# A change to a kernel

A Trainium2 kernel in raw Bass. Each change is traced through the code before it is run; then its result is given, and at the end why.

## The inputs

The reference program's inputs, by name, type and shape:

~~~text
x: float32 [8, 512, 512]
ctx_768: float32 [8, 512, 384]
L0_xattn_Wv: float32 [256, 512]
L0_xattn_bv: float32 [256]
L0_xattn_Wt: float32 [256, 384]
L0_xattn_bt: float32 [256]
L0_ffn_w1: float32 [2048, 512]
L0_ffn_conv_w: float32 [2048, 1, 3]
L0_ffn_conv_b: float32 [2048]
L0_ffn_w2: float32 [512, 2048]
L1_xattn_w_q: float32 [512, 512]
L1_xattn_b_q: float32 [512]
L1_xattn_w_k: float32 [384, 512]
L1_xattn_b_k: float32 [512]
L1_xattn_w_v: float32 [384, 512]
L1_xattn_b_v: float32 [512]
L1_xattn_w_o: float32 [512, 512]
L1_xattn_b_o: float32 [512]
L1_ffn_W_r: float32 [512, 512]
L1_ffn_W_k: float32 [512, 512]
L1_ffn_W_v: float32 [512, 512]
L1_ffn_mu_r: float32 [512]
L1_ffn_mu_k: float32 [512]
~~~

## The kernel

This version passes the check below. Parts that the changes do not touch are left out, as marked.

~~~python
from contextlib import ExitStack
import numpy as np
import concourse.bass as bass
from concourse import mybir
F32 = mybir.dt.float32
F16 = mybir.dt.float16
BF16 = mybir.dt.bfloat16
ALU = mybir.AluOpType
ACT = mybir.ActivationFunctionType
AX = mybir.AxisListType
P = 128
B, S, D = 8, 512, 512
DC, H0, F = 384, 256, 2048
NH, DH = 16, 32
TT = S // P
KD, KC, KH, KF = D // P, DC // P, H0 // P, F // P
NG = 4
EPS_LN = 1e-5
EPS_DEN = 1e-8
ROUND = 1.5 * 2.0 ** 23
# ... lines 21 to 23 left out
class Tally:
    def __init__(self, sem, per, by=1, base=0):
        self.sem, self.per, self.by, self.base = sem, per, by, base
    def count(self, b, k):
        return b * (self.per * self.by) + k * self.by + 1 + self.base
    def wait(self, eng, b, k):
        n = self.count(b, k)
        if isinstance(n, int) and n <= 1 + self.base:
            return
# ... lines 33 to 43 stand in the diff
        "cl p qkf qkh qkl vp V mx red mT mrow sc ex pv sum dn av rc an ab ah al o res bo part xf xh xl", 1) | each(
        "shq0 shk0 shq1 shk1 shq2 shk2 shq3 shk3 md0 md1 md2 md3", 1)
    m = each("hi lo raw", 0) | norm(1) | each("zf", 1 + TT) | each("zth ztl", TT) | each("zT0 zT1 zT2 zT3", 2 * 16) | each("part xf xh xl", 1 + KD) | each(
        "kp kf kk kh kl rp r vp y x out", 1)
    return dict(a=a, f=f, s=s, m=m)
AGAIN = (("s", "m0", "mv"), ("m", "zth", "w"), ("m", "ztl", "y"), ("m", "zT0", "add"), ("m", "zT1", "dot"),
         ("m", "zT2", "st"), ("m", "zT3", "z"))
def program(nc, x_d, ctx_d, wv_d, bv_d, wt_d, bt_d, w1_d, cw_d, cb_d, w2_d,
            wq_d, bq_d, wk_d, bk_d, wvv_d, bvv_d, wo_d, bo_d, wr_d, wkk_d, wvo_d, mur_d, muk_d, out_d):
    with ExitStack() as ctx:
        X = ctx.enter_context(nc.sbuf_tensor("X", [P, B * TT * D], F32))
        ident = ctx.enter_context(nc.sbuf_tensor("ident", [P, P], F32))
        ones = ctx.enter_context(nc.sbuf_tensor("ones", [P, P], F32))
        mhalf = ctx.enter_context(nc.sbuf_tensor("mhalf", [P, TT], F32))
        pairs = [ctx.enter_context(nc.psum_tensor(f"bank{i}", [P, 2, 512], F32)) for i in range(4)]
        banks = [pairs[i // 2][:, i % 2, :] for i in range(8)]
        def tile(b, q):
            return X[:, bass.ds(b * (TT * D) + q * D, D)]
        again = {(stage, name) for stage, name, _ in AGAIN}
        sems = {stage: {n: ctx.enter_context(nc.semaphore(f"{stage}_{n}")) for n in names if (stage, n) not in again}
                for stage, names in starts().items()}
        for stage, name, first in AGAIN:
            sems[stage][name] = sems["a"][first]
        env = dict(nc=nc, X=X, ident=ident, ones=ones, mhalf=mhalf, banks=banks, pairs=pairs, tile=tile, sems=sems)
# ... lines 68 to 74 stand in the diff
                   cf=cx[:, 0:2 * KC * S].bitcast(F32).rearrange("p (c s) -> p c s", s=S),
                   ch=rows_of(cx, 2 * KC, 3 * KC), cl=rows_of(cx, 3 * KC, 4 * KC),
                   z=env["wkv"][:, 0:2 * TT * D].bitcast(F32).rearrange("p (q d) -> p q d", d=D))
        with ExitStack() as ffn:
            raw = [ffn.enter_context(nc.sbuf_tensor(n, [P, k], F32))
                   for n, k in (("w1raw", KD * F + 4 * KH * S), ("w2raw", KD * F))]
            fm = lambda n, shape, dt=F32: ffn.enter_context(nc.sbuf_tensor("f_" + n, shape, dt))
            env.update(w1q=raw[0][:, 0:KD * F // 2].bitcast(F16), cb=fm("cb", [P, KF]), cwm=fm("cwm", [P, 3 * KF]),
                       am=fm("am", [P, TT]), s1=fm("s1", [P, TT]), rs1=fm("rs1", [P, TT]),
                       wm=fm("wm", [P, 2]), wr=fm("wr", [P, 2]), nround=fm("nround", [P, 1]), round_c=fm("round", [P, 1]))
            f_sem = lambda n: sems["f"][n]
            f_tally = lambda n, per: Tally(f_sem(n), per)
            env.update(f=dict(st=fm("st", [P, TT, 6]), mv=fm("mv", [P, TT, 2]), ve=fm("ve", [P, TT]),
                              rstd=fm("rstd", [P, TT]), z=env["z"]),
                       f_am=f_tally("am", 3), f_r1=f_tally("r1", TT), f_r2=f_tally("r2", TT))
# ... lines 90 to 97 stand in the diff
        if value:
            e.sem_inc(env["sems"][stage][n], value)
def norm_tools(env, a, sem, tally, load=None, parts=False):
    nc, X, tile = env["nc"], env["X"], env["tile"]
    st, mv, ve, rstd, z = a["st"], a["mv"], a["ve"], a["rstd"], a["z"]
    s_st, s_mv, s_ve, s_rstd, s_z, s_T = (tally(n, per) for n, per in
                                          (("st", TT), ("mv", TT), ("ve", 1), ("rstd", 1), ("z", TT), ("T", KD)))
    def stats(e, b, q):
        if load is not None and q == 0:
            load.wait(e, b, 1)
        e.bn_stats(st[:, q, :], tile(b, q)).then_inc(s_st.sem, 1)
    def moments(e, b):
        for q in range(TT):
            s_st.wait(e, b, q + 1)
            e.bn_aggr(mv[:, q, :], st[:, q, :]).then_inc(s_mv.sem, 1)
    def normalise(e, b, tiles=range(TT)):
        if 0 in tiles:
            s_rstd.wait(e, b, 1)
            s_T.wait(e, b, 0)
        for q in tiles:
            e.tensor_scalar(z[:, q, :], tile(b, q), mv[:, q, 0:1], rstd[:, q:q + 1],
                            ALU.subtract, ALU.mult).then_inc(s_z.sem, 1)
# ... lines 120 to 124 left out
    def pool(e, b):
        s_mv.wait(e, b, TT)
        s_z.wait(e, b, 0)
        e.tensor_scalar(ve[:, :], mv[:, :, 1], EPS_LN, None, ALU.add).then_inc(s_ve.sem, 1)
        s_ve.wait(e, b, 1)
        e.tensor_tensor(rstd[:, :], ve[:, :], env["mhalf"][:, :], ALU.pow).then_inc(s_rstd.sem, 1)
    def chunk(e, b, c, bank, src=None):
# ... lines 132 to 142 left out
def load_split(items, s_raw, s_hi, s_lo):
    def sync(e, which=range(len(items))):
        for n in which:
            src, stage, hi, lo = items[n]
            e.dma_start(stage.rearrange("p (c n) -> p c n", n=src.shape[2]), src).then_inc(s_raw[n], 16)
    def scalar(e, which=range(len(items))):
        for n in which:
            src, stage, hi, lo = items[n]
            e.wait_ge(s_raw[n], 16)
            e.activation(hi, stage, ACT.Copy, scale=WS).then_inc(s_hi, 1)
    def vector(e, which=range(len(items))):
        for n in which:
            src, stage, hi, lo = items[n]
            e.wait_ge(s_hi, n + 1)
            e.scalar_tensor_tensor(lo, stage, WS, hi, ALU.mult, ALU.subtract).then_inc(s_lo, 1)
# ... lines 158 to 161 left out
def cosine_attention(env, x_d, ctx_d, wv_d, bv_d, wt_d, bt_d, raw, w1_d, w2_d, cw_d, cb_d):
    nc, X, tile, banks, ident, ones = (env[k] for k in ("nc", "X", "tile", "banks", "ident", "ones"))
    with ExitStack() as ctx:
        sb = lambda n, shape, dt=F32: ctx.enter_context(nc.sbuf_tensor("a_" + n, shape, dt))
        sem = lambda n: env["sems"]["a"][n]
        a = dict(st=sb("st", [P, TT, 6]), mv=sb("mv", [P, TT, 2]), ve=sb("ve", [P, TT]), rstd=sb("rstd", [P, TT]),
                 z=env["z"])
        zh, zl, cf, ch, cl = (env[k] for k in ("zh", "zl", "cf", "ch", "cl"))
        wvh, wvl = sb("wvh", [P, KD * H0], F16), sb("wvl", [P, KD * H0], F16)
        wth, wtl = sb("wth", [P, KC * H0], F16), sb("wtl", [P, KC * H0], F16)
        bias = sb("bias", [P, 2 * KH])
        stage = raw[0][:, KD * F:]
        pf, sq = (stage[:, k * 2 * KH * S:(k + 1) * 2 * KH * S].rearrange("p (m s) -> p m s", s=S) for k in range(2))
        ph, pl = (env["rows_of"](env["wq"], k * 2 * KH, (k + 1) * 2 * KH) for k in range(2))
        nt, nmr = sb("nt", [P, S]), sb("nmr", [P, TT])
# ... lines 177 to 179 left out
        cw = sb("cw", [P, 3 * KF])
        am, s1, rs1, s_am, s_r1, s_r2 = (env[k] for k in ("am", "s1", "rs1", "f_am", "f_r1", "f_r2"))
        cb, cwm, wm, wr, w1q, nround, round_c = (env[k] for k in ("cb", "cwm", "wm", "wr", "w1q", "nround", "round_c"))
        PARTS = (4, 8)
        wsum, totals = sb("wsum", [P, sum(PARTS)]), sb("total", [P, 2])
        SUMS = {1: ((0, 0), (0, 1)), 2: ((0, 2), (0, 3)), 4: ((1, 0),), 5: ((1, 1), (1, 2)), 6: ((1, 3), (1, 4)),
                B - 1: ((1, 5), (1, 6), (1, 7))}
        QUANT, STATS_AT = {3: 0, 4: 1, 5: 2, 6: 3}, 3
# ... lines 188 to 193 stand in the diff
        s_ch, s_cl = tally("ch", 1), tally("cl", 1)
        s_proj, s_pf, s_sq = tally("proj", 2 * KH), tally("pf", 2 * KH), tally("sq", 2 * KH)
        s_ph, s_pl = tally("ph", 2 * KH), tally("pl", 2 * KH)
        s_norm, s_root, s_rec = tally("norm", 2), tally("root", 2), tally("rec", 2)
        s_nmr = tally("nmr", 2)
        s_wp, s_wm, s_wt = (sem(n) for n in ("wp", "wm", "wt"))
        s_dot, s_w, s_y, s_add = tally("dot", TT), tally("w", TT), tally("y", TT), tally("add", TT)
        order = [*range(KH, 2 * KH), *range(KH)]
        stats, moments, normalise, ln_p, chunk, ln_t, s_T, s_z, s_rstd = norm_tools(env, a, sem, tally, s_x, parts=True)
        f_stats, f_moments, f_normalise, f_ln_p, f_chunk, _, f_T, f_z, f_rstd = \
            env["f_norm"]
        ws, wa, wvec = load_split([
            (wt_d.rearrange("(c p) n -> p c n", p=P), stage[:, KD * H0:(KD + KC) * H0], wth[:, :], wtl[:, :]),
            (wv_d.rearrange("(c p) n -> p c n", p=P), stage[:, 0:KD * H0], wvh[:, :], wvl[:, :])],
            s_raw, s_hi, s_lo)
        def steps(e, step):
            for b in range(B):
                step(b, b == B - 1)
# ... lines 212 to 219 stand in the diff
            e.dma_start(bias[:, 0:KH], bv_d).then_inc(s_bias, 16)
            e.dma_start(bias[:, KH:2 * KH], bt_d).then_inc(s_bias, 16)
# ... lines 222 to 224 left out
            def body(b):
                s_x.wait(e, b, 0)
                e.dma_start(X[:, bass.ds(b * (TT * D), TT * D)].rearrange("p (q d) -> p q d", d=D),
                            x_d[bass.ds(b * S, S), :].rearrange("(q p) d -> p q d", p=P)).then_inc(s_x.sem, 16)
                s_cl.wait(e, b, 0)
                e.dma_start(cf[:, :, :], ctx_d[bass.ds(b * DC, DC), :].rearrange("(c p) s -> p c s", p=P))\
# ... lines 231 to 233 left out
        def _(e):
            e.memset(ident[:, :], 0.0).then_inc(s_const, 1)
            e.memset(ones[:, :], 1.0).then_inc(s_const, 1)
            e.memset(env["mhalf"][:, :], -0.5).then_inc(s_const, 1)
            e.wait_ge(s_const, 3)
            e.affine_select(out=ident[:, :], in_=ident[:, :], compare_op=ALU.not_equal, fill=1.0,
                            base=0, pattern=[[-1, P]], channel_multiplier=1).then_inc(s_const, 1)
            e.memset(nround[:, :], -ROUND).then_inc(s_const, 1)
            e.memset(round_c[:, :], ROUND).then_inc(s_const, 1)
            def context(b):
                s_ch.wait(e, b, 1)
                e.tensor_tensor(cl[:, :, :], cf[:, :, :], ch[:, :, :], ALU.subtract).then_inc(s_cl.sem, 1)
            def split(b, i):
                m = order[i]
                if i == 0:
# ... lines 249 to 256 stand in the diff
                s_rstd.wait(e, b, 1)
                e.tensor_tensor(nmr[:, :], mv[:, :, 0], rstd[:, :], ALU.mult).then_inc(s_nmr.sem, 1)
# ... lines 259 to 265 stand in the diff
                split(b, 1)
                if not last:
                    ln_p(e, b + 1)
                    centre(b + 1)
                split(b, 2)
                split(b, 3)
                if not last:
# ... lines 273 to 279 stand in the diff
            def high(b, c):
                s_proj.wait(e, b, 0)
                s_T.wait(e, b, c + 1)
                e.activation(zh[:, c, :], T[c][:, :], ACT.Copy).then_inc(s_zh.sem, 1)
            def project(b, i):
# ... lines 285 to 290 left out
                e.activation(pf[:, m, :], bank[:, :], ACT.Identity, bias=bias[:, m:m + 1], scale=1 / WS)\
# ... lines 292 to 296 left out
                e.activation(ph[:, m, :], pf[:, m, :], ACT.Copy).then_inc(s_ph.sem, 1)
# ... lines 298 to 300 left out
            def normalised(b, q):
                s_nmr.wait(e, b, 2)
                s_T.wait(e, b, 0)
                e.activation(z[:, q, :], tile(b, q), ACT.Identity, bias=nmr[:, q:q + 1], scale=rstd[:, q:q + 1])\
                    .then_inc(s_z.sem, 1)
            def context(b):
                s_cf.wait(e, b, 1)
                s_proj.wait(e, b, KH - 2 * KH)
                e.activation(ch[:, :, :], cf[:, :, :], ACT.Copy).then_inc(s_ch.sem, 1)
# ... lines 310 to 313 left out
            def root_v(b):
                s_norm.wait(e, b, 2)
# ... lines 316 to 326 stand in the diff
                e.activation(z[:, q, :], z[:, q, :], ACT.Copy, scale=s1[:, q:q + 1], bias=ROUND)\
                    .then_inc(s_r1.sem, 1)
# ... lines 329 to 335 stand in the diff
                e.activation(zh[:, c, :], T[c][:, :], ACT.Copy).then_inc(s_zh.sem, 1)
            e.wait_ge(s_const, 6)
            for n, (r, src) in enumerate(zip(raw, (w1_d, w2_d))):
                e.dma_start(r[:, 0:KD * F].rearrange("p (c n) -> p c n", n=src.shape[1]),
                            src.rearrange("(c p) n -> p c n", p=P)).then_inc(s_raw[n], 16)
            def step(b, last):
# ... lines 342 to 344 left out
                if not last:
                    context(b + 1)
                    normalised(b + 1, 0)
                    normalised(b + 1, 1)
# ... lines 349 to 364 left out
        def _(e):
            def low(b, c):
                s_zh.wait(e, b, c + 1)
                e.tensor_tensor(zl[:, c, :], T[c][:, :], zh[:, c, :], ALU.subtract).then_inc(s_zl.sem, 1)
# ... lines 369 to 387 left out
            def quantised(i):
                piece = raw[0][:, i * F:(i + 1) * F]
                e.wait_ge(s_ws, PARTS[0])
                e.tensor_scalar(piece, piece, wr[:, 0:1], 1.0, ALU.mult, ALU.min).then_inc(s_wt, 1)
                e.wait_ge(s_wt, 2 * i + 1)
                e.tensor_scalar(piece, piece, -1.0, ROUND, ALU.max, ALU.add).then_inc(s_wt, 1)
            def token_scales():
                f_z.wait(e, 0, TT)
                e.tensor_reduce(am[:, :], z[:, :, :], AX.X, ALU.max, apply_absolute_value=True).then_inc(s_am.sem, 1)
# ... lines 397 to 404 left out
            def low_f(c):
                s_zh.wait(e, B, c + 1)
                e.tensor_tensor(zl[:, c, :], T[c][:, :], zh[:, c, :], ALU.subtract).then_inc(s_zl.sem, 1)
# ... lines 408 to 417 left out
            def weight(b, q):
                s_y.wait(e, b, q - 1)
                e.tensor_scalar(w[:, q % 2, :], NT[:, :], rv[:, q:q + 1], 1.0 / EPS_DEN, ALU.mult, ALU.min)\
                    .then_inc(s_w.sem, 1)
            def weigh(b, q):
                s_w.wait(e, b, q + 1)
                s_dot.wait(e, b, q + 1)
                s_add.wait(e, b, max(q - 1, 0))
                e.tensor_tensor(y[:, q % 2, :], DB[q][:, :], w[:, q % 2, :], ALU.mult).then_inc(s_y.sem, 1)
            def tokens(b):
# ... lines 428 to 437 stand in the diff
                else:
                    s_T.wait(e, b, KD)
# ... lines 440 to 451 left out
                reciprocals(b)
                weight(b, 0)
# ... lines 454 to 468 stand in the diff
                        f_stats(e, 0, q)
                    f_moments(e, 0)
# ... lines 471 to 474 left out
        def _(e):
            e.wait_ge(s_const, 4)
            def project(b, i):
# ... lines 478 to 481 left out
                if i == KH:
                    s_zl.wait(e, b, KD)
                    if b == 0:
                        e.wait_ge(s_lo, 2)
                if i < 2:
                    s_y.wait(e, b, i - 1)
# ... lines 488 to 490 left out
                for c in range(k):
                    cols = slice(c * H0 + (m % KH) * P, c * H0 + (m % KH + 1) * P)
# ... lines 493 to 529 left out
            def total(i):
                e.wait_ge(s_ws, sum(PARTS) + 2 if i else PARTS[0] + 1)
                s_root.wait(e, B - 1 if i else 2, 2)
                e.matmul(NV[:, 8 + i:9 + i], ones[:, :], totals[:, i:i + 1], start=True, stop=True).then_inc(s_wp, 1)
            def transposed(b, c, prev=None):
# ... lines 535 to 539 left out
                if prev is not None and c < 2:
                    s_zl.wait(e, prev, c + 1)
                if prev is not None and c >= 2:
                    s_y.wait(e, prev, c - 1)
# ... lines 544 to 547 left out
            def step(b, last):
# ... lines 549 to 560 left out
                    dots_low(b, q)
                if last:
                    total(1)
# ... lines 564 to 570 stand in the diff
        sb = lambda n, shape, dt=F32: ctx.enter_context(nc.sbuf_tensor("f_" + n, shape, dt))
        sem = lambda n: env["sems"]["f"][n]
        tally = lambda n, per, by=1: Tally(sem(n), per, by)
        z, mv, rstd = (env["f"][k] for k in ("z", "mv", "rstd"))
        am, s1, rs1, s_am, s_r1, s_r2 = (env[k] for k in ("am", "s1", "rs1", "f_am", "f_r1", "f_r2"))
        w1q, cb, cwm, wm, wr, nround, round_c = (env[k] for k in ("w1q", "cb", "cwm", "wm", "wr", "nround", "round_c"))
        w2q = sb("w2q", [P, KF * D], F16)
        w1raw, w2raw = raw
        NG, NQ = 8, 8
        pairs = w1raw[:, KD * F // 2:].rearrange("p (j s i) -> p j s i", s=S, i=2)
# ... lines 581 to 583 left out
        zz, wq, wkv, cf, ch = (env[k] for k in ("zz", "wq", "wkv", "cf", "ch"))
        zh = lambda odd, c: (zz, wq)[odd][:, c * S:(c + 1) * S]
        zl = lambda odd, c: (zz, wq)[odd][:, (KD + c) * S:(KD + c + 1) * S]
        raw_q = w1q[:, 0:2 * KD * D].bitcast(F32)
        raw_k = w1q[:, 2 * KD * D:2 * (KD + KC) * D].bitcast(F32)
        next_h = (wq[:, 0:KD * D], wkv[:, 0:KC * D])
        next_l = (wq[:, KD * D:2 * KD * D], wkv[:, KC * D:2 * KC * D])
        nmr = sb("nmr", [P, TT])
# ... lines 592 to 608 left out
        HB, AB, OB = banks[0:3], banks[3], banks[4:8]
        NHB = len(HB)
        s_wd, s_ws, s_wt, s_wq, s_c = (sem(n) for n in ("wd", "ws", "wt", "wq", "c"))
        s_zh, s_zl = tally("zh", KD), tally("zl", KD)
        s_h, s_y, s_c1, s_g = (tally(n, KF) for n in ("h", "y", "c1", "g"))
# ... lines 614 to 620 left out
        s_tm = sem("tm")
        stats, moments, normalise, ln_p, chunk, ln_t, s_T, s_z, s_rstd = env["f_norm"]
# ... lines 623 to 639 left out
        def slot(e, b, r):
            if r < NQ:
                s_l2.wait(e, b - 1, r + NQ + 1 if r + NQ + 1 < KF else s_l2.per)
# ... lines 643 to 651 left out
            step(B - 1, 1, True, True, False, False, True)
        block = ctx.enter_context(nc.Block())
        @block.sync
# ... lines 655 to 660 stand in the diff
            e.wait_ge(s_wd, 32)
            s_g.wait(e, B - 1, KF)
            s_pk.wait(e, B - 1, s_pk.per)
            e.dma_start(cf, ctx_d[0:DC, :].rearrange("(c p) s -> p c s", p=P)).then_inc(s_wd, 16)
        @block.gpsimd
        def _(e):
# ... lines 667 to 673 left out
            def tap(b, odd, j):
                s_t.wait(e, b, nsplit(j + 1))
                s_c1.wait(e, b, j + 1)
                o = y[j % NY][:, 0:S - 1]
                e.tensor_tensor(o, o, t[:, (nsplit(j) + odd) % NTP, 0:S - 1], ALU.add).then_inc(s_c3.sem, 1)
            def centre(b):
                s_rstd.wait(e, b, 1)
                e.tensor_tensor(nmr[:, :], mv[:, :, 0], rstd[:, :], ALU.mult).then_inc(s_nmr.sem, 1)
                s_nmr.wait(e, b, 1)
                e.tensor_scalar(nmr[:, :], nmr[:, :], -1.0, None, ALU.mult).then_inc(s_nmr.sem, 1)
            def step(b, odd, has_a, has_c, ahead, ahead2, extra=False):
                for j in range(KF):
                    if has_c:
                        for r in in_step(lambda r: SCALED[r] - KF, j):
                            scaled(b - 2, odd, r)
                    if has_a:
                        for r in in_step(lambda r: SCALED[r], j):
                            scaled(b - 1, 1 - odd, r)
                    if ahead2 and j == 9:
                        ln_p(e, b + 2)
                        centre(b + 2)
                    if j not in DIRECT:
                        tap(b, odd, j)
            ln_p(e, 1)
            centre(1)
# ... lines 699 to 704 stand in the diff
                s_h.wait(e, b - 1, 0)
                s_T.wait(e, b, c + 1)
                e.activation(zh(odd, c), bank[:, :], ACT.Copy).then_inc(s_zh.sem, 1)
            def middle(b, odd, j):
                s_g.wait(e, b, j - NY + 1)
                s_h.wait(e, b, j + 1)
                e.activation(y[j % NY], hb(odd, j), ACT.Identity, bias=cb[:, j:j + 1],
                             scale=cwm[:, 3 * j + 1:3 * j + 2]).then_inc(s_y.sem, 1)
            def late(b, odd, j):
                p = nsplit(j)
                s_c3.wait(e, b, p + 1 - NTP if odd or p >= NTP else min(p - 1, 0))
                e.activation(t[:, (p + odd) % NTP, 0:S - 1], hb(odd, j)[:, 1:S], ACT.Copy,
                             scale=cwm[:, 3 * j + 2:3 * j + 3]).then_inc(s_t.sem, 1)
            def silu(b, odd, j, reused):
                if j in DIRECT:
                    s_c1.wait(e, b, j + 1)
# ... lines 721 to 728 left out
            def whole(b, odd, r):
                slot(e, b, r)
                s_u.wait(e, b, r + 1)
                e.activation(gq[:, r % NQ, :], g(odd, ORDER[r]), ACT.Copy, bias=RAISE).then_inc(s_ga.sem, 1)
# ... lines 733 to 736 left out
            def normalised(b, q):
                s_nmr.wait(e, b, 2)
                s_T.wait(e, b, 0)
                e.activation(z[:, q, :], tile(b, q), ACT.Identity, bias=nmr[:, q:q + 1], scale=rstd[:, q:q + 1])\
                    .then_inc(s_z.sem, 1)
# ... lines 742 to 804 left out
        def _(e):
            def ratio(i):
                piece = w2raw[:, i * F:(i + 1) * F]
                e.tensor_scalar(piece, piece, wr[:, 1:2], 1.0, ALU.mult, ALU.min).then_inc(s_wt, 1)
            def ternary(i):
                piece = w2raw[:, i * F:(i + 1) * F]
# ... lines 811 to 841 left out
            def largest(b, odd, k):
# ... lines 843 to 849 left out
                src = others if odd and k == 0 else pairs
# ... lines 851 to 935 left out
        def _(e):
            def linear1(b, odd, j):
                if j == 0:
                    s_zl.wait(e, b, KD)
                s_c1.wait(e, b, j + 1 - NHB if odd or j >= NHB else min(j - 1, 0))
                for c in range(KD):
                    cols = slice(c * F + j * P, c * F + (j + 1) * P)
                    e.matmul(hb(odd, j), w1q[:, cols], zh(odd, c), start=(c == 0), stop=False)
                    last = e.matmul(hb(odd, j), w1q[:, cols], zl(odd, c), start=False, stop=(c == KD - 1))
                last.then_inc(s_h.sem, 1)
            def maxima(b):
                s_pk.wait(e, b, s_pk.per)
# ... lines 948 to 965 left out
            def linear2(b, r, split=False):
                if r == 0:
                    s_res.wait(e, b, 0)
                    if split:
                        s_zl.wait(e, b + 2, KD)
# ... lines 971 to 973 left out
            def transposed(b, c, has_c, extra):
# ... lines 975 to 977 left out
                elif has_c:
                    s_res.wait(e, b - 3, c)
# ... lines 980 to 986 stand in the diff
                    if has_a:
                        for r in in_step(lambda r: SECOND[r], j):
                            linear2(b - 1, r, ahead or extra)
                    if not has_a and j == 15:
                        e.wait_ge(s_wq, 1)
                        s_zl.wait(e, b + 1, 1)
                        for i in range(KF):
                            last = e.matmul(AB[:, :], ident16[:, :], w2q[:, i * D:(i + 1) * D],
                                            start=(i == 0), stop=(i == KF - 1))
                        last.then_inc(s_ws, 1)
                    if has_a and j == 4:
                        if not has_c:
                            e.wait_ge(s_wq, 2)
                        maxima(b - 1)
                    if has_a and j == 7:
# ... lines 1002 to 1009 left out
            for r in range(13, KF):
                linear2(B - 2, r)
            spread(B - 1)
            s_res.wait(e, B - 1, 0)
            unshift()
# ... lines 1015 to 1021 stand in the diff
    Q_AT = ((-1, -1, 1, 3), (-1, -1, 1, 3), (0, 1, 2, 3), (0, 1, 2, 3))
    K_AT = ((3, 5, 7), (5, 7, 7), (7, 7.5, 11), (3, 3.5, 5))
# ... lines 1024 to 1035 left out
    with ExitStack() as ctx:
        sb = lambda n, shape, dt=F32: ctx.enter_context(nc.sbuf_tensor("s_" + n, shape, dt))
        sem = lambda n: env["sems"]["s"][n]
        tally = lambda n, per, by=1: Tally(sem(n), per, by)
        z = sb("z", [P, TT, D])
        a = dict(st=sb("st", [P, TT, 6]), mv=sb("mv", [P, TT, 2]), ve=sb("ve", [P, TT]), rstd=sb("rstd", [P, TT]),
                 z=z)
        zz, cx, wq, wkv, mu, omu = (env[k] for k in ("zz", "cx", "wq", "wkv", "mu", "omu"))
        rows_of, zh, zl, cf, ch, cl = (env[k] for k in ("rows_of", "zh", "zl", "cf", "ch", "cl"))
        qkh = (rows_of(cx, 4 * KC, 4 * KC + 2), sb("qkh", [P, 2, S], F16))
        qkl = rows_of(cx, 4 * KC + 2, 4 * KC + 4)
# ... lines 1047 to 1053 stand in the diff
        mx, mrow = sb("mx", [P, 4, TT]), sb("mrow", [4 * TT, P], F16)
        E = sb("E", [P, 12, S])
        AT = sb("AT", [P, 2, S])
# ... lines 1057 to 1065 left out
        MX, MAXED, NUM, DEN, R6, R7 = banks[0:4], pairs[0:2], banks[4], banks[5], banks[6], banks[7]
# ... lines 1067 to 1069 left out
        s_hi, s_lo, s_b, s_c = (sem(n) for n in ("hi", "lo", "b", "c"))
        s_raw = [sem(f"raw{i}") for i in range(4)]
        s_cf = tally("cf", 1, 16)
        s_zh, s_zl, s_ch, s_cl = tally("zh", KD), tally("zl", KD), tally("ch", KC), tally("cl", 1)
        s_p, s_qkf, s_qkh, s_qkl = (tally(n, 2 * NG) for n in ("p", "qkf", "qkh", "qkl"))
        s_vp, s_V = tally("vp", NG), tally("V", NG)
        s_sh = [[tally(f"sh{n}{m}", NSH, 16) for n in "qk"] for m in range(NG)]
        s_mx, s_red = tally("mx", TT * NG), tally("red", 2 * TT * NG)
        s_m0 = Tally(sem("m0"), TT, 1, B * TT)
# ... lines 1079 to 1085 stand in the diff
        s_part, s_xf, s_xh, s_xl = (tally(n, 2 * KD) for n in ("part", "xf", "xh", "xl"))
        norm_env = dict(env, tile=lambda b, q: tile(0 if isinstance(b, int) and b == B else b, q))
        stats, moments, normalise, ln_p, chunk, ln_t, s_T, s_z, s_rstd = norm_tools(norm_env, a, sem, tally, parts=True)
        es = E[:, :, :].rearrange("p u s -> p (u s)")
        ws, wa, wvec = load_split([(d.rearrange("(c p) n -> p c n", p=P), st[:, o:o + k * D], wh[n][:, :], wl[n][:, :])
                                   for n, k, d, st, o in (("v", KC, wv_d, es, 0), ("o", KD, wo_d, es, SLOT[2] * S))],
# ... lines 1092 to 1110 left out
        def stack(e, b, m, w, which=range(12)):
# ... lines 1112 to 1115 left out
            dst = (QA, KA)[w]
# ... lines 1117 to 1124 left out
        def _(e):
            def context(b):
                s_cl.wait(e, b, 0)
                e.dma_start(cf[:, :, :], (ctx_d[bass.ds(b * DC, DC), :]).rearrange("(c p) s -> p c s", p=P))\
                    .then_inc(s_cf.sem, 16)
# ... lines 1130 to 1134 left out
            def step(b, m, first, last):
                proj, nxt, div, late = what(b, m, first, last)
                if m == 0 and not last:
                    context(b + 1)
# ... lines 1139 to 1142 left out
                if proj:
                    stack(e, *proj, 0)
                if last and m == 2:
                    e.wait_ge(s_sc.sem, s_sc.count(b, 16 * 2))
# ... lines 1147 to 1154 stand in the diff
            for dst, src in ((bv, bv_d), (bo, bo_d)):
                e.dma_start(dst[:, :], src).then_inc(s_raw[3], 16)
            ws(e, (1,))
            stack(e, 0, 1, 0)
            stack(e, 0, 1, 1)
            e.dma_start(mu[:, 0:KD], muk_d).then_inc(s_raw[2], 16)
            e.dma_start(mu[:, KD:2 * KD], mur_d).then_inc(s_raw[2], 16)
            steps(step, e)
            for k in range(2):
                e.wait_ge(s_sc.sem, s_sc.count(B - 1, 16 * (NG - 1 + k)))
                e.dma_start(raw_r[:, k * HALF:(k + 1) * HALF].rearrange("p (c n) -> p c n", n=D),
                            wr_d[k * KD // 2 * P:(k + 1) * KD // 2 * P, :].rearrange("(c p) n -> p c n", p=P))\
                    .then_inc(s_raw[(3, 0)[k]], 16)
        @block.gpsimd
        def _(e):
            def context(b):
                s_ch.wait(e, b, KC)
                e.tensor_tensor(cl[:, :, :], cf[:, :, :], ch[:, :, :], ALU.subtract).then_inc(s_cl.sem, 1)
            def low(b, m, w, f=qkf[:, :]):
                s_sh[(m - 1) % NG][w].wait(e, b, NSH if m else 0)
                s_qkh.wait(e, b, 2 * m + w + 1)
                e.tensor_tensor(qkl[:, w, :], f, qkh[m % 2][:, w, :], ALU.subtract).then_inc(s_qkl.sem, 1)
            def summed(b, m, p, i):
# ... lines 1178 to 1180 left out
                e.tensor_tensor(into, into, other, ALU.add).then_inc(s_sum.sem, 1)
            def divided(b, m):
                s_o.wait(e, b, 0)
                s_ah.wait(e, b, m + 1)
                e.tensor_tensor(atl[:, m, :], AT[:, m % 2, :], ath[:, m, :], ALU.subtract).then_inc(s_al.sem, 1)
            def mixed(i):
# ... lines 1187 to 1190 left out
                e.tensor_tensor(xl[:, i, :], xf[i % 3], xh[:, i, :], ALU.subtract).then_inc(s_xl.sem, 1)
            def step(b, m, first, last):
                proj, nxt, div, late = what(b, m, first, last)
# ... lines 1194 to 1212 left out
                if last and m == 1:
# ... lines 1214 to 1216 left out
                    e.tensor_scalar(omu[:, :], mu[:, :], -1.0, 1.0, ALU.mult, ALU.add).then_inc(s_c, 1)
# ... lines 1218 to 1224 left out
                    mixed(0)
                    mixed(1)
# ... lines 1227 to 1233 stand in the diff
            e.memset(KA[MROW:MROW + 1, 0, :, :], MS).then_inc(s_c, 1)
            e.wait_ge(s_c, 1)
# ... lines 1236 to 1244 left out
            for q in range(TT):
                e.wait_ge(s_ah.sem, s_ah.count(B - 1, NG) + q)
                cols = slice(q * P, (q + 1) * P)
# ... lines 1248 to 1250 left out
        def _(e):
            def high(b, c, bank):
                s_p.wait(e, b, -1)
                s_T.wait(e, b, c + 1)
                e.activation(zh[:, c, :], bank[:, :], ACT.Copy).then_inc(s_zh.sem, 1)
            def context(b, c):
                s_cf.wait(e, b, 1)
                s_vp.wait(e, b, 0)
                e.activation(ch[:, c, :], cf[:, c, :], ACT.Copy).then_inc(s_ch.sem, 1)
            def queries(b, m, w, bank=None, f=None):
                if f is None:
                    s_qkl.wait(e, b, 2 * m + w)
                    f = qkf[:, :]
                s_p.wait(e, b, 2 * m + w + 1)
                e.activation(f, (bank or (R7 if w else banks[q_bank(m)]))[:, :], ACT.Identity, bias=(bq, bk)[w][:, m:m + 1],
                             scale=1 / WS).then_inc(s_qkf.sem, 1)
                s_sh[(m - 2) % NG][w].wait(e, b, NSH if m >= 2 else 0)
                s_mx.wait(e, b, TT * (m - 1))
                s_qkf.wait(e, b, 2 * m + w + 1)
                e.activation(qkh[m % 2][:, w, :], f, ACT.Copy).then_inc(s_qkh.sem, 1)
# ... lines 1271 to 1321 left out
            def step(b, m, first, last):
                proj, nxt, div, late = what(b, m, first, last)
# ... lines 1324 to 1346 left out
                for u in range(UNITS):
# ... lines 1348 to 1364 left out
                    if proj and u == 3:
                        queries(*proj, 0)
                    if late and u == 7 and m == 1:
                        divided(*late)
                    if proj and u == (11 if m == 2 else 7):
                        queries(*proj, 1)
# ... lines 1371 to 1374 left out
                    if late and u == 11 and (m == 0 or m == 3 and not last):
                        divided(*late)
# ... lines 1377 to 1383 stand in the diff
            queries(0, 1, 0, R6)
            queries(0, 1, 1)
# ... lines 1386 to 1389 left out
            for q in range(TT):
                cols = slice(q * P, (q + 1) * P)
                e.wait_ge(s_an.sem, s_an.count(B - 1, NG) + q)
                e.activation(AT[:, 1, cols], AT[:, 1, cols], ACT.Identity, bias=bv[:, NG - 1:NG]).then_inc(s_ab.sem, 1)
                e.wait_ge(s_ab.sem, s_ab.count(B - 1, NG) + q)
                e.activation(ath[:, NG - 1, cols], AT[:, 1, cols], ACT.Copy).then_inc(s_ah.sem, 1)
# ... lines 1396 to 1398 left out
            e.activation(mixed_h[1][0][:, HALF:], raw_r[:, HALF:], ACT.Copy, scale=WS).then_inc(s_hi, 1)
        @block.vector
        def _(e):
            def low(b, c, bank):
                s_zh.wait(e, b, c + 1)
                e.tensor_tensor(zl[:, c, :], bank[:, :], zh[:, c, :], ALU.subtract)\
                    .then_inc(s_zl.sem, 1)
            def maxima(b, m, q):
                s_mT.wait(e, b, m)
                s_mx.wait(e, b, TT * m + q + 1)
                for i in range(2):
                    e.tensor_reduce(mx[:, 2 * i:2 * i + 2, q], MAXED[i][:, :, :], AX.X, ALU.max).then_inc(s_red.sem, 1)
            def reciprocals(b, m, i, n):
                s_dn.wait(e, b, 8 * (m + 1))
                e.reciprocal(DEN[:, i * n:(i + 1) * n], DEN[:, i * n:(i + 1) * n]).then_inc(s_rc.sem, 1)
            def divide(b, m):
                s_av.wait(e, b, m + 1)
# ... lines 1416 to 1429 left out
            def step(b, m, first, last):
                proj, nxt, div, late = what(b, m, first, last)
# ... lines 1432 to 1479 left out
            for i in range(TT):
                cols = slice(i * P, (i + 1) * P)
# ... lines 1482 to 1490 left out
        def _(e):
# ... lines 1492 to 1499 left out
            def queries(b, m, w, c, bank=None):
                bank = bank or (7 if w else q_bank(m))
                n, k, xh, xl = (("q", KD, zh, zl), ("k", KC, ch, cl))[w]
                if c == 0:
                    if m == 0:
                        (s_zl, s_cl)[w].wait(e, b, (KD, 1)[w])
                    if bank in reader:
                        take(bank)
                    reader[bank] = (s_qkf, b, 2 * m + w + 1)
                cols = lambda x: lambda c: x[n][:, c * D + m * P:c * D + (m + 1) * P]
                last = product(banks[bank][:, :], cols(wh), cols(wl), lambda c: xh[:, c, :], lambda c: xl[:, c, :], c, k)
                if c == k - 1:
                    last.then_inc(s_p.sem, 1)
            def values(b, m, t, i=None):
                begin = i is not None
# ... lines 1515 to 1519 left out
                cols = lambda x: lambda c: x["v"][:, c * D + m * P:c * D + (m + 1) * P]
# ... lines 1521 to 1570 left out
            def output(b, q, c, i=6, end=False):
# ... lines 1572 to 1583 left out
                cols = lambda x: lambda c: x["o"][:, c * D:(c + 1) * D]
# ... lines 1585 to 1587 left out
            def step(b, m, first, last):
                proj, nxt, div, late = what(b, m, first, last)
# ... lines 1590 to 1635 left out
            def begin(m, w):
                for c in range((KD, KC)[w]):
                    queries(0, m, w, c, 6 + w)
            def first_maxima(q, i):
                s_red.wait(e, 0, max(2 * q + i - 1, 0))
                for h in range(2 * i, 2 * i + 2):
# ... lines 1642 to 1648 stand in the diff
            first_maxima(0, 0)
            first_maxima(0, 1)
            begin(1, 1)
# ... lines 1652 to 1667 left out
            for h in range(4):
                e.matmul(DEN[h * DH:(h + 1) * DH, :], ones[:, 0:DH], E[:, SLOT[3] + h, :], start=False, stop=True)\
                    .then_inc(s_dn.sem, 1)
# ... lines 1671 to 1673 left out
def channel_mix(env, wvo_d, out_d):
    nc, X, tile, banks, ident = (env[k] for k in ("nc", "X", "tile", "banks", "ident"))
    with ExitStack() as ctx:
        sb = lambda n, shape, dt=F32: ctx.enter_context(nc.sbuf_tensor("m_" + n, shape, dt))
        sem = lambda n: env["sems"]["m"][n]
        tally = lambda n, per, by=1: Tally(sem(n), per, by)
        a = dict(st=sb("st", [P, TT, 6]), mv=sb("mv", [P, TT, 2]), ve=sb("ve", [P, TT]), rstd=sb("rstd", [P, TT]),
                 z=sb("z", [P, TT, D]))
        zz, cx, wq, wkv, mu, omu = (env[k] for k in ("zz", "cx", "wq", "wkv", "mu", "omu"))
# ... lines 1683 to 1696 left out
        s_raw = [sem("raw")]
# ... lines 1698 to 1702 left out
        s_rp, s_r, s_vp, s_y, s_x = (tally(n, TT) for n in ("rp", "r", "vp", "y", "x"))
        s_out = tally("out", 1, 16)
        stats, moments, _, ln_p, _, _, _, s_z, s_rstd = norm_tools(env, a, sem, tally, parts=True)
        ws, wa, wvec = load_split([(wvo_d.rearrange("(c p) n -> p c n", p=P), stage[:, :], wh[2], wl[2])], s_raw, s_hi, s_lo)
        block = ctx.enter_context(nc.Block())
        @block.sync
        def _(e):
# ... lines 1710 to 1716 left out
            def transposed(b):
                for q in range(TT):
                    cols = slice(q * P, (q + 1) * P)
# ... lines 1720 to 1732 left out
        def _(e):
# ... lines 1734 to 1742 left out
            def joined(b, q):
# ... lines 1744 to 1746 left out
                cols = slice(q * P, (q + 1) * P)
# ... lines 1748 to 1823 left out
        def _(e):
# ... lines 1825 to 1830 left out
            def normalise(b, q):
                s_rstd.wait(e, b, 1)
                e.tensor_scalar(z[:, q, :], tile(b, q), mv[:, q, 0:1], rstd[:, q:q + 1],
                                ALU.subtract, ALU.mult).then_inc(s_z.sem, 1)
# ... lines 1835 to 1843 left out
            def add(b, q):
                s_y.wait(e, b, q + 1)
                e.tensor_tensor(tile(b, q), tile(b, q), y[:, q % 2, :], ALU.add).then_inc(s_x.sem, 1)
# ... lines 1847 to 1876 left out
        def _(e):
# ... lines 1878 to 1883 left out
            def keys(b):
                for m in range(KD):
# ... lines 1886 to 1888 left out
                    cols = lambda w: lambda c: w[:, c * D + m * P:c * D + (m + 1) * P]
# ... lines 1890 to 1950 left out
~~~

## The check

Each version is built for the chip and then run in the instruction-level simulator with its race detector on. The run must end, and the outputs must be finite and agree with the reference within bounds. A version can fail by a data race, a semaphore race, a deadlock, NaN or inf, wrong values, a read of memory that it has not written, or a refusal by the build. The simulator fills memory that was never written with NaN and refuses most reads of bytes that still belong to an earlier tile.

## Change 1, to the kernel above

~~~diff
--- before.py
+++ after.py
@@ -33,11 +33,12 @@
         eng.wait_ge(self.sem, n)
         if not isinstance(n, int) and eng.engine in (mybir.EngineType.Pool, mybir.EngineType.DVE, mybir.EngineType.SP):
             eng.nop(nofuse=True)
+BEGUN = 2
 def starts():
     each = lambda names, value: {n: value for n in names.split()}
     norm = lambda batch: each("st mv z", 1 + batch * TT) | each("ve rstd", 1 + batch) | each("T", 1 + batch * KD)
     a = each("hi lo bias const ws wp wm wt raw0 raw1", 0) | norm(0) | each(
-        "x cf zh zl ch cl proj pf sq ph pl norm root rec nmr dot w y add", 1)
+        "x cf zh zl ch cl proj pf sq ph pl norm root rec dot w y add", 1) | each("nmr", 3)
     f = each("wd ws wt wq c tm", 0) | norm(0) | each("am r1 r2", 1) | each(
         "h y c1 g t c3 pk c2 aT am2 rs2 bc s2b u gq ga l2 res", 1) | each("nmr", 3) | each("zh zl", 1 + KD)
     s = each("hi lo b c raw0 raw1 raw2 raw3 m0", 0) | norm(1) | each("zh zl", 1 + KD) | each("ch", 1 + KC) | each("cf", 17) | each(
@@ -68,7 +69,8 @@
         sm = lambda n, shape, dt=F32: ctx.enter_context(nc.sbuf_tensor("sm_" + n, shape, dt))
         env.update(zz=sm("zz", [P, 2 * KD * (S + 1)], F16), cx=sm("cx", [P, 4 * KD * S], F16),
                    wq=sm("wq", [P, 2 * KD * D], F16), wkv=sm("wkv", [P, 4 * KC * D], F16),
-                   mu=sm("mu", [P, 2 * KD]), omu=sm("omu", [P, 2 * KD]))
+                   mu=sm("mu", [P, 2 * KD]), omu=sm("omu", [P, 2 * KD]),
+                   bq=sm("bq", [P, D // P]), bk=sm("bk", [P, D // P]))
         rows_of = lambda x, lo, hi: x[:, lo * S:hi * S].rearrange("p (c s) -> p c s", s=S)
         zz, cx = env["zz"], env["cx"]
         env.update(rows_of=rows_of, zh=rows_of(zz, 0, KD), zl=rows_of(zz, KD, 2 * KD),
@@ -90,8 +92,8 @@
             f_tile = lambda b, q: tile(0 if isinstance(b, int) and b == B else b, q)
             env.update(f_norm=norm_tools(dict(env, tile=f_tile), env["f"], f_sem, f_tally, parts=True))
             cosine_attention(env, x_d, ctx_d, wv_d, bv_d, wt_d, bt_d, raw, w1_d, w2_d, cw_d, cb_d)
-            ternary_ffn(env, raw, w2_d, ctx_d, wq_d, wk_d)
-        softmax_attention(env, ctx_d, bq_d, bk_d, wvv_d, bvv_d, wo_d, bo_d, wr_d, wkk_d, mur_d, muk_d)
+            ternary_ffn(env, raw, w2_d, ctx_d, wq_d, wk_d, bq_d, bk_d)
+        softmax_attention(env, ctx_d, wvv_d, bvv_d, wo_d, bo_d, wr_d, wkk_d, mur_d, muk_d)
         channel_mix(env, wvo_d, out_d)
 def credit(e, env, stage):
     for n, value in starts()[stage].items():
@@ -188,6 +190,7 @@
         T, PB, NT, NV, DB = banks[0:2] + banks[6:8], banks[2:4], banks[4], banks[5], banks[6:8] + banks[2:4]
         tally = lambda n, per, by=1: Tally(sem(n), per, by)
         s_x, s_cf = tally("x", 1, 16), tally("cf", 1, 16)
+        s_first = [env["sems"]["s"][n] for n in ("sum", "dn", "av")] + [s_x.sem]
         s_hi, s_lo, s_bias, s_const, s_ws = (sem(n) for n in ("hi", "lo", "bias", "const", "ws"))
         s_raw, LOADED = [sem(f"raw{i}") for i in range(2)], 32
         s_zh, s_zl = tally("zh", KD), tally("zl", KD)
@@ -212,8 +215,8 @@
         block = ctx.enter_context(nc.Block())
         @block.sync
         def _(e):
-            e.dma_start(X[:, 0:TT * D].rearrange("p (q d) -> p q d", d=D),
-                        x_d[0:S, :].rearrange("(q p) d -> p q d", p=P)).then_inc(s_x.sem, 16)
+            for q in range(TT):
+                e.dma_start(X[:, q * D:(q + 1) * D], x_d[q * P:(q + 1) * P, :]).then_inc(s_first[q], 16)
             e.dma_start(cf[:, :, :], ctx_d[0:DC, :].rearrange("(c p) s -> p c s", p=P)).then_inc(s_cf.sem, 16)
             ws(e)
             credit(e, env, "a")
@@ -249,8 +252,8 @@
                     s_dot.wait(e, b, 0)
                 s_ph.wait(e, b, i + 1)
                 e.tensor_tensor(pl[:, m, :], pf[:, m, :], ph[:, m, :], ALU.subtract).then_inc(s_pl.sem, 1)
-            def add(b):
-                for q in range(TT):
+            def add(b, last):
+                for q in range(TT - 1 if last else TT):
                     s_y.wait(e, b, q + 1)
                     e.tensor_tensor(tile(b, q), tile(b, q), y[:, q % 2, :], ALU.add).then_inc(s_add.sem, 1)
             def centre(b):
@@ -259,7 +262,6 @@
                 s_nmr.wait(e, b, 1)
                 e.tensor_scalar(nmr[:, :], nmr[:, :], -1.0, None, ALU.mult).then_inc(s_nmr.sem, 1)
             ln_p(e, 0)
-            centre(0)
             context(0)
             def step(b, last):
                 split(b, 0)
@@ -273,7 +275,7 @@
                     context(b + 1)
                 if b == STATS_AT + 1:
                     f_ln_p(e, 0)
-                add(b)
+                add(b, last)
             steps(e, step)
         @block.scalar
         def _(e):
@@ -316,11 +318,9 @@
                 e.activation(nv[:, :], NV[:, 0:TT], ACT.Sqrt).then_inc(s_root.sem, 1)
             context(0)
             wa(e, (0,))
-            for q in range(TT):
-                normalised(0, q)
-            wa(e, (1,))
             for c in range(KD):
                 high(0, c)
+            wa(e, (1,))
             e.wait_ge(s_bias, 64)
             def rescaled(q):
                 s_am.wait(e, 0, 3)
@@ -329,7 +329,7 @@
             def settled(i):
                 e.wait_ge(s_wt, 2 * (i + 1))
                 piece = slice(i * F, (i + 1) * F)
-                e.activation(w1q[:, piece], raw[0][:, piece], ACT.Copy, bias=-ROUND)
+                e.activation(w1q[:, piece], raw[0][:, piece], ACT.Copy, bias=-ROUND).then_inc(s_const, 1)
             def high_f(c):
                 s_proj.wait(e, B, 0)
                 f_T.wait(e, 0, c + 1)
@@ -428,10 +428,18 @@
                 for q in range(TT):
                     stats(e, b, q)
                 moments(e, b)
-            tokens(0)
-            wvec(e)
+            for q in range(TT):
+                if q < TT - 1:
+                    e.wait_ge(s_first[q], 16)
+                else:
+                    s_x.wait(e, 0, 1)
+                e.bn_stats(a["st"][:, q, :], tile(0, q)).then_inc(sem("st"), 1)
+            moments(e, 0)
+            normalise(e, 0)
+            wvec(e, (0,))
             for c in range(KD):
                 low(0, c)
+            wvec(e, (1,))
             def step(b, last):
                 if not last:
                     tokens(b + 1)
@@ -454,15 +462,19 @@
                 weight(b, 1)
                 weigh(b, 0)
                 weigh(b, 1)
+                if last:
+                    for c in range(KD):
+                        low_f(c)
                 weight(b, 2)
                 weight(b, 3)
                 weigh(b, 2)
                 weigh(b, 3)
-                for c in range(KD):
-                    if not last:
+                if last:
+                    s_y.wait(e, b, TT)
+                    e.tensor_tensor(tile(b, TT - 1), tile(b, TT - 1), y[:, 1, :], ALU.add).then_inc(s_add.sem, 1)
+                else:
+                    for c in range(KD):
                         low(b + 1, c)
-                    else:
-                        low_f(c)
                 if b == STATS_AT:
                     s_add.wait(e, 0, TT)
                     for q in range(TT):
@@ -564,7 +576,15 @@
                 for c in range(KD):
                     transposed(b + 1, c, b)
             steps(e, step)
-def ternary_ffn(env, raw, w2_d, ctx_d, wq_d, wk_d):
+            s_zl.wait(e, B, KD)
+            e.wait_ge(s_const, 6 + KD)
+            for j in range(BEGUN):
+                for c in range(KD):
+                    cols = slice(c * F + j * P, c * F + (j + 1) * P)
+                    e.matmul(banks[j][:, :], w1q[:, cols], zh[:, c, :], start=(c == 0), stop=False)
+                    last = e.matmul(banks[j][:, :], w1q[:, cols], zl[:, c, :], start=False, stop=(c == KD - 1))
+                last.then_inc(env["sems"]["f"]["h"], 1)
+def ternary_ffn(env, raw, w2_d, ctx_d, wq_d, wk_d, bq_d, bk_d):
     nc, X, banks, ident, ones = (env[k] for k in ("nc", "X", "banks", "ident", "ones"))
     tile = lambda b, q: env["tile"](0 if isinstance(b, int) and b == B else b, q)
     with ExitStack() as ctx:
@@ -655,6 +675,8 @@
         def _(e):
             credit(e, env, "s")
             credit(e, env, "m")
+            for name, src in (("bq", bq_d), ("bk", bk_d)):
+                e.dma_start(env[name][:, :], src).then_inc(env["sems"]["s"]["b"], 16)
             s_h.wait(e, B - 1, KF)
             for r, d in ((raw_q, wq_d), (raw_k, wk_d)):
                 e.dma_start(r.rearrange("p (c n) -> p c n", n=D), d.rearrange("(c p) n -> p c n", p=P)).then_inc(s_wd, 16)
@@ -699,6 +721,8 @@
             steps(e, step)
             for r in (12, 13, 14, 15):
                 scaled(B - 2, 0, r)
+            e.wait_ge(s_wq, 5)
+            e.tensor_tensor(env["cl"][:, :, :], cf[:, :, :], ch[:, :, :], ALU.subtract).then_inc(env["sems"]["s"]["cl"], 1)
         @block.scalar
         def _(e):
             def high(b, odd, c, bank):
@@ -980,7 +1004,8 @@
                 chunk(e, b, c, zbank(c))
             def step(b, odd, has_a, has_c, ahead, ahead2, extra=False):
                 for j in range(KF):
-                    linear1(b, odd, j)
+                    if has_a or j >= BEGUN:
+                        linear1(b, odd, j)
                     if has_c:
                         for r in in_step(lambda r: SECOND[r] - KF, j):
                             linear2(b - 2, r)
@@ -1015,7 +1040,16 @@
             for r in range(KF):
                 e.wait_ge(s_ga.sem, s_ga.count(B - 1, r + 1))
                 products(r)
-def softmax_attention(env, ctx_d, bq_d, bk_d, wv_d, bv_d, wo_d, bo_d, wr_d, wkk_d, mur_d, muk_d):
+            s_zl.wait(e, B, KD)
+            s_c1.wait(e, B - 1, KF)
+            e.wait_ge(s_tm, KF + 1)
+            for c in range(KD):
+                cols = slice(c * D, c * D + P)
+                e.matmul(HB[0][:, :], next_h[0][:, cols], zh(0, c), start=(c == 0), stop=False)
+                e.matmul(HB[0][:, :], next_h[0][:, cols], zl(0, c), start=False, stop=False)
+                last = e.matmul(HB[0][:, :], next_l[0][:, cols], zh(0, c), start=False, stop=(c == KD - 1))
+            last.then_inc(env["sems"]["s"]["p"], 1)
+def softmax_attention(env, ctx_d, wv_d, bv_d, wo_d, bo_d, wr_d, wkk_d, mur_d, muk_d):
     nc, X, tile, banks, pairs, ident, ones = (env[k] for k in ("nc", "X", "tile", "banks", "pairs", "ident", "ones"))
     UNITS = 4 * TT
     NSH = 12
@@ -1047,7 +1081,7 @@
         part_w = lambda x, k, i: x[:, i * k * D:(i + 1) * k * D]
         wh = dict(q=part_w(wq, KD, 0), k=part_w(wkv, KC, 0), v=part_w(wkv, KC, 2), o=sb("woh", [P, KD * D], F16)[:, :])
         wl = dict(q=part_w(wq, KD, 1), k=part_w(wkv, KC, 1), v=part_w(wkv, KC, 3), o=sb("wol", [P, KD * D], F16)[:, :])
-        bq, bk, bv, bo = sb("bq", [P, NG]), sb("bk", [P, NG]), sb("bv", [P, NG]), sb("bo", [P, D])
+        bq, bk, bv, bo = env["bq"], env["bk"], sb("bv", [P, NG]), sb("bo", [P, D])
         qkf = sb("qkf", [P, S])
         QA, KA = sb("QA", [P, NG, 4, S], F16), sb("KA", [P, NG, 4, S], F16)
         V = sb("V", [P, NG, TT, 4 * DH])
@@ -1079,7 +1113,7 @@
         s_mT, s_mrow = tally("mT", NG), tally("mrow", NG)
         s_md = [tally(f"md{m}", 1, 16) for m in range(NG)]
         s_sc, s_ex, s_pv = tally("sc", 16 * NG), tally("ex", 16 * NG), tally("pv", 16 * NG)
-        s_sum, s_dn, s_av = tally("sum", 4 * NG), tally("dn", 8 * NG), tally("av", NG)
+        s_sum, s_dn, s_av = (Tally(sem(n), per, 1, 16) for n, per in (("sum", 4 * NG), ("dn", 8 * NG), ("av", NG)))
         s_rc, s_an = tally("rc", 2 * NG), tally("an", NG)
         s_ab, s_ah, s_al = (tally(n, NG) for n in ("ab", "ah", "al"))
         s_o, s_res, s_bo = tally("o", TT), tally("res", TT), tally("bo", TT)
@@ -1147,8 +1181,6 @@
                     e.wait_ge(s_raw[2], 32)
                     e.dma_start(raw_k.rearrange("p (c n) -> p c n", n=D), wkk_d.rearrange("(c p) n -> p c n", p=P))\
                         .then_inc(s_raw[2], 16)
-            for dst, src in ((bq, bq_d), (bk, bk_d)):
-                e.dma_start(dst[:, :], src).then_inc(s_b, 16)
             ws(e, (0,))
             stack(e, 0, 0, 0)
             stack(e, 0, 0, 1, range(7, 12))
@@ -1227,7 +1259,6 @@
                 e.tensor_tensor(tile(b, m), tile(b, m), bo[:, :], ALU.add).then_inc(s_bo.sem, 1)
                 if last and m == 3:
                     divided(b, 2)
-            context(0)
             low(0, 0, 0)
             low(0, 0, 1, AT[:, 0, :])
             s_qkl.wait(e, 0, 2)
@@ -1377,7 +1408,7 @@
                 if last and m == 3:
                     divided(b, 2)
             e.wait_ge(s_b, 32)
-            queries(0, 0, 0, R6)
+            queries(0, 0, 0, banks[0])
             wa(e, (0,))
             queries(0, 0, 1, R7, AT[:, 0, :])
             stack(e, 0, 0, 1, range(7))
@@ -1642,7 +1673,6 @@
                     head = slice(h * DH, (h + 1) * DH)
                     last = e.matmul(MX[h][:, :], qkh[0][head, 0, q * P:(q + 1) * P], qkh[0][head, 1, :], start=True, stop=True)
                 last.then_inc((s_m0, s_mx)[i].sem, 1)
-            begin(0, 0)
             begin(0, 1)
             begin(1, 0)
             s_qkh.wait(e, 0, 2)
~~~

### Trace

1. Hunks in order.
- `BEGUN = 2`; `a_nmr` starts at 3 instead of 1.
- `bq`, `bk` move to the outer scope, shape [P, 4].
- Call signatures change.
- `s_first` = `s_sum`, `s_dn`, `s_av` of stage "s", plus `a_x`.
- Batch 0 of X loads as four DMAs, one per `s_first[q]`.
- GpSimd `add` skips q = 3 on the last batch; `centre(0)` goes.
- ScalarE drops `normalised(0, q)`; `wa(e, (1,))` moves after `high(0, c)`; `settled` increments `s_const`.
- VectorE inlines `bn_stats`, runs `normalise(e, 0)`, splits `wvec`; on the last batch `low_f` moves earlier and VectorE adds tile 3.
- TensorE ends stage "a" with two `linear1` groups into banks 0, 1, incrementing `f_h`.
- Stage "f": `bq`/`bk` DMAs on `s_b`; GpSimd writes `cl`; `linear1` skipped for j < 2 at b = 0; TensorE ends with the first query into `HB[0]`, incrementing `s_p`.
- Stage "s": base 16 for `sum`, `dn`, `av`; removed `bq`/`bk` DMAs, GpSimd `context(0)`, `begin(0, 0)`; `queries(0, 0, 0, banks[0])`.

2. `s_first`. Are the waits unambiguous? `sum`, `dn`, `av` are 0 in stage "a", since `credit(e, env, "s")` runs in stage "f". Each takes one DMA, and `wait_ge(s_first[q], 16)` is the full count. q = 3 waits `s_x.wait(e, 0, 1)` = 0 + 16 + 1 = 17: DMA 16 plus credit 1, as before. After the credit each holds 17; `count(0, 0)` = 1 + 16 = 17 and the skip test `n <= 1 + self.base` matches. `AGAIN` aliases only stage "a" names, so no clash. The later `s_x.wait(e, b, 0)` for b = 1 is 17, still meaning tile 3 landed; the next DMA targets other columns of X.

3. `nmr`. Without `centre(0)` the two increments are replaced by the start value: `count(1, 1)` = 2 + 1 + 1 = 4, reached from 3 by the first write of `centre(1)`; `count(1, 2)` = 5. First reader `normalised(1, q)` waits 5. Consistent.

4. `normalise(e, 0)` waits `s_rstd` count 2 (GpSimd `ln_p(e, 0)`, which waits `s_mv` 5 from `moments`), then gives four `s_z` increments, the number removed from ScalarE. `mv` and `rstd` are rewritten for batch 1: `bn_aggr` follows on VectorE behind `s_st.wait`, and `ln_p(1)` has `s_z.wait(e, b, 0)` = 5, so the reads are complete for `rstd`. For `mv`, the `low(0, c)` waits chain through `s_zh`, `s_T`, and the transposes of z, which need the z writes; `tokens(1)` comes after them.

5. Weight split order. ScalarE: `wa(0)`, `high(0, 0..3)`, `wa(1)`. VectorE: `wvec(0)` waits `s_hi` 1, `low`, `wvec(1)` waits `s_hi` 2. Cycle? `high(0, c)` needs `s_T`, which needs z from VectorE `normalise`, issued before `wvec(0)`. TensorE's `s_lo` 2 wait sits at `i == KH`, after the transposes. `s_proj.wait(e, 0, 0)` is skipped. No cycle in the printed lines. `s_raw` sees 16 from `ws` and later 16 from the w1/w2 DMAs, issued after both `wa` waits on the same queue.

6. Last batch, `low_f` moved between `weigh(7, 1)` and `weight(7, 2)`. `low_f(c)` waits `s_zh` count(8, c+1), from `high_f(c)`, which waits `f_T`. TensorE `transposed(8, c, 7)`: c < 2 waits `s_zl.wait(e, 7, c + 1)`; c = 2, 3 write banks 6, 7 = `DB[0]`, `DB[1]` and wait `s_y.wait(e, 7, c - 1)`, at most `weigh(7, 1)`, already issued. So no wait on `weigh(7, 2)`. ScalarE lines 349 to 364 are left out. `low_f` overwrites `zl`: `high_f` has `s_proj.wait(e, B, 0)`, covering the batch 7 projections through `s_zh`.

7. VectorE add of tile (7, 3): `s_y.wait(e, 7, 4)` orders it after `weigh(7, 3)` wrote `y[:, 1, :]`. `s_add` now gets GpSimd increments (q = 0, 1, 2) and one from VectorE. Could a wait be met by either? Waits in batch 7: `max(q - 1, 0)` = 0, 0, 1, 2, all before the VectorE increment in VectorE's own order; count(7, 2) = 31 needs GpSimd q = 0, 1. GpSimd q = 2 and VectorE race to 32/33, but no printed line waits on 32. Two SBUF inputs both start at partition 0.

8. TensorE tail of stage "a". Banks 0, 1 are `T[0]`, `T[1]`; readers `high_f`, `low_f` are covered by `s_zl.wait(e, B, KD)`. `s_const`: six GpSimd increments plus four `settled` = 10 = `6 + KD`. Does the new incrementer blur waits 3, 4, 6? `settled` runs on ScalarE after its own `e.wait_ge(s_const, 6)`, so all six precede it. `QUANT` has four entries, i = 0..3; the calls are left out. `w1q` piece i covers columns i·F..(i+1)·F, all read only after 10. Operands F16 in SBUF, output [128, 512] fp32 is one bank, `start` on c = 0.

9. `f_h` increments happen in stage "a": who credits stage "f"? The printed credits are "a" in stage "a", "s" and "m" in stage "f"; `f_T`, `s_am` are waited in stage "a", so the "f" credit is also there, in left-out lines. After two increments `f_h` = 3 = count(0, 2). `hb(0, 0)`, `hb(0, 1)` need to be banks 0, 1; the `hb` definition is left out, `HB = banks[0:3]`. The skipped waits: `s_zl.wait(e, 0, KD)` = 5 equals the start `1 + KD`; `s_c1` with `min(j - 1, 0)` is skipped anyway. `zh(0, c)` is `zz[:, c*S:(c+1)*S]`, same rows as stage "a" `zh`.

10. `bq`/`bk` DMAs: `s_b` start 0, two DMAs give 32, `e.wait_ge(s_b, 32)` remains in stage "s". Outer tensors add 32 bytes per partition.

11. GpSimd `cl` in stage "f". `cl` is rows 9..12 of `cx`, `cf` rows 0..6, `ch` 6..9. `s_ch` starts at `1 + KC` and `cf` at 17, so stage "f" already writes both. The guard is `e.wait_ge(s_wq, 5)`; the increments of `s_wq` are left out, so whether 5 marks the `ch` write cannot be read. `s_cl` goes 1 → 2 = count(0, 1), matching TensorE's key wait. Its increment follows the credit by many waits. Whether stage "f" aliases rows 9..12 of `cx` is also in left-out lines.

12. TensorE tail of stage "f". `next_h[0]` = `wq[:, 0:2048]`, `next_l[0]` = `wq[:, 2048:4096]`, equal to `wh["q"]`, `wl["q"]`. Their writers are left out; the guards are `s_tm` 17 and `s_zl.wait(e, B, KD)` = 8·4 + 4 + 1 = 37, which is start 5 plus batches 1..8. `s_c1.wait(e, 7, 16)` frees bank 0 of VectorE readers; the definitions of `hb` and `zbank` are not printed. `s_p` becomes 2 = count(0, 1), the wait in `queries`.

13. Stage "s": ScalarE reads `banks[0]` = `MX[0]`; TensorE `first_maxima` overwrites it. Ordered? `s_qkh.wait(e, 0, 2)` precedes it, and `qkh` writes follow the bank read through `s_qkf.wait`. Bank 6: `begin(1, 0)` now writes it with no earlier `reader` entry from `begin(0, 0)`; no reader remains, as the first ScalarE read moved to bank 0. Removed `(s_zl).wait` is replaced by the block boundary.

14. Weighing. No printed line gives a certain fault: counts agree in steps 2, 3, 8, 9, 11, 12. The riskiest new accesses are the `cl` write guarded by `e.wait_ge(s_wq, 5)` and the `wq` read guarded by `e.wait_ge(s_tm, KF + 1)`, whose incrementers are unseen; a miss there would be a data race. The forecast is a pass.

Verdict before the run: it passes the check (chance of passing: 66 in 100).

### Result

The version failed with a semaphore race.

~~~text
SemaphoreRace: Activation (I-395) increments semaphore 118:a_zh from 2 to 3 and is not ordered after DVE (I-869)'s wait for it >= 2, which can be met by SP (I-67) (incremented it to 1) and also by this update: on hardware the wait may pass after either.
~~~

## Trying a fix

`low(0, 0)` on VectorE is the wait on `a_zh` for 2: SP's credit of 1 plus `high(0, 0)`. The named update, from 2 to 3, is ScalarE's `high(0, 1)`. It follows `high(0, 0)`, but neither the wait nor the credit, so two ScalarE updates alone could give 2. Before the change, `normalised(0, q)` waited for `nmr` 3, one credit plus two increments. `credit` goes through the names in order, and `nmr` stood behind `zh`, so that wait covered the `zh` credit. The change removed it; the chain through `normalise(e, 0)` now carries only the `a_x` wait for 17, and `x` is credited before `zh`. A repair must put the other credits before that wait passes. Crediting `x` last does so for `zh` and likewise for `proj`, `pf`, `ph` and the rest, where a wait beside `high` would serve ScalarE only.

~~~diff
--- before.py
+++ after.py
@@ -39,5 +39,5 @@
     norm = lambda batch: each("st mv z", 1 + batch * TT) | each("ve rstd", 1 + batch) | each("T", 1 + batch * KD)
     a = each("hi lo bias const ws wp wm wt raw0 raw1", 0) | norm(0) | each(
-        "x cf zh zl ch cl proj pf sq ph pl norm root rec dot w y add", 1) | each("nmr", 3)
+        "cf zh zl ch cl proj pf sq ph pl norm root rec dot w y add", 1) | each("nmr", 3) | each("x", 1)
     f = each("wd ws wt wq c tm", 0) | norm(0) | each("am r1 r2", 1) | each(
         "h y c1 g t c3 pk c2 aT am2 rs2 bc s2b u gq ga l2 res", 1) | each("nmr", 3) | each("zh zl", 1 + KD)
~~~

The wait for 17 before the last `bn_stats` now follows every stage "a" credit, and moments, `normalise(e, 0)`, transposes and `high(0, c)` follow it. All start values and counts stay; only semaphore numbering and credit order move. The first three `bn_stats` still precede that wait, so `a_st` keeps some risk, though the run got past its waits. The unseen `s_wq` and `s_tm` guards and bank uses in stage "f" may hide a second fault. Chance of passing: 66 in 100.

The patched version passed the check.

The run confirms that crediting `x` last closes this race with real order. It gives up no part of the change; nothing was run on a chip. Whether the first three `bn_stats`, still ahead of the wait for 17, are safe on a chip is not shown. "A repair must" and "would serve ScalarE only" are false: a wait for `nmr` 3 before `high(0, 0)` also orders `low` through `s_zh` and is another place to mend. "Carries only the `a_x` wait for 17" is too narrow: the chain also waits on `mv` and `rstd`, and ScalarE's `context(0)` waits for `cf` 17, but all of these are credited before `zh`. The link from z through the transposes to `s_T` rests on left-out lines (132 to 142, 535 to 539 and 544 to 547).

## Why change 1 failed

The deciding rule comes from the message and the checker's treatment of counts: an increment that a wait did not count is safe when ordered after the wait, or after the increments that it counted, the credit included. Before the change, `s_nmr.wait(e, b, 2)` inside `normalised(0, q)` gave the second kind of order.

Likely only the checker objects (not run on a chip). A count of 2 always holds at least one ScalarE increment, and the Trainium skill, "PSUM — Partial Sum Buffer", calls that queue strict FIFO; that its increments also land in that order is inferred.

The trace in hindsight. Step 3 is right on the counts of `nmr` but fell short: "Without `centre(0)` the two increments are replaced by the start value ... Consistent." It checked the totals but treated start values as present from the outset. They are `e.sem_inc` instructions that SP issues after the first DMAs and `ws(e)`.

No step listed the waits that left with `normalised(0, q)`. Step 4 counted only its `s_z` increments, and step 5 tested the new ScalarE order only for a cycle and for `s_raw`: "No cycle in the printed lines."

The printed code showed the fault. `credit` walks `starts()[stage].items()`, and comparing that order with the printed waits left ahead of `high(0, 0)` gives none that needs a credit at or after `zh`.

Step 14, "No printed line gives a certain fault", is therefore false. The patched version keeps the two risks named in step 14, `e.wait_ge(s_wq, 5)` and `e.wait_ge(s_tm, KF + 1)`, and the check raised neither.

To carry over. Where semaphores get their start values from increments issued in sequence by one engine, and a change removes an early wait, check for each wait on such a semaphore the increments it does not count: one is safe when it is still ordered after the wait, or after the increments that it counts, the semaphore's own credit included. A wait, on the engine that makes the increments and ahead of the first of them, that needs a credit issued at or after that one orders them after the semaphore's own credit.
